# A change to a kernel

A Trainium2 kernel in raw Bass. Each change is traced through the code before it is run; then its result is given, and at the end why.

## The inputs

From the reference program:

~~~python
kernel_name = 'mk_decoder_preln_d1_seqx_r4_64c6d7'
~~~

The reference program's inputs, by name, type and shape:

~~~text
x: float32 [4, 512, 512]
itok_BxS_13_99985: int32 [4, 512]
ctx_2048: float32 [4, 512, 512]
L0_attn_Wq: float32 [512, 512]
L0_attn_bq: float32 [512]
L0_attn_Wk: float32 [512, 512]
L0_attn_bk: float32 [512]
L0_attn_Wv: float32 [512, 512]
L0_attn_bv: float32 [512]
L0_attn_Wo: float32 [512, 512]
L0_attn_bo: float32 [512]
L0_ffn_w_gate: float32 [2048, 512]
L0_ffn_w_up: float32 [2048, 512]
L0_ffn_w_down: float32 [512, 2048]
L0_ffn_ln_weight: float32 [2048]
~~~

## The kernel

This version passes the check below. Parts that the changes do not touch are left out, as marked.

~~~python
from contextlib import ExitStack
import numpy as np
import concourse.bass as bass
from concourse import mybir
F32, F32R, BF16, I32 = mybir.dt.float32, mybir.dt.float32r, mybir.dt.bfloat16, mybir.dt.int32
ALU, ACT, AX = mybir.AluOpType, mybir.ActivationFunctionType, mybir.AxisListType
P = 128
BATCH, SEQ, D = 4, 512, 512
TOK = BATCH * SEQ
HEADS, HD = 16, 32
GH = P // HD
HG = HEADS // GH
DK = D // P
TT = SEQ // P
# ... lines 15 to 20 left out
EXPERTS, VOCAB = 4, 25000
IDS_PER_EXPERT = VOCAB // EXPERTS
IDS = TOK // P
ROUTED_TILES = TOK // P + EXPERTS - 1
RING = 4
STEP_LOOPS = (ROUTED_TILES - 1 - 3) // RING
ROUTE_COUNTED, ROUTE_STEPS = 10, 32
F = 2048
FK, FC = F // P, 4
CHK = F // FC
TILES = TOK // P
FFN_LOOPS = (TILES - 1 - 3) // RING
WCHUNKS = 4
CHUNK = D * F // P // WCHUNKS
PIECES = 2 * WCHUNKS
QMAX, Q_EPS, RMS_EPS = 127.0, 1e-5, 1e-6
ROUND = 1.5 * 2.0 ** 23
def attention_phase(nc, io, x1, slot_tokens, sh):
    xin = io["x"]
    with ExitStack() as ctx:
        def sb(name, shape, dt=F32):
            return ctx.enter_context(nc.sbuf_tensor(name, shape, dt))
        def ps(name, shape, dt=F32):
            return ctx.enter_context(nc.psum_tensor(name, shape, dt))
        def sem(name):
            return ctx.enter_context(nc.semaphore(name))
        ident, rows, expert_of = sh["ident"], sh["rows"], sh["expert_of"]
        xn, v_next = sh["xn"], sh["v_next"]
        w_hi = {n: sb(f"w{n}_hi", [P, DK, D], F32R) for n in "qkvo"}
        w_lo = {n: sb(f"w{n}_lo", [P, DK, D], F32R) for n in "qkvo"}
        bq_sb, bk_sb = sb("bq_sb", [P, HG]), sb("bk_sb", [P, HG])
        bv_sb, bo_sb = sb("bv_sb", [P, D]), sb("bo_sb", [P, D])
# ... lines 53 to 59 left out
        xT_hi, xT_lo = sb("xT_hi", [P, DK, SEQ], F32R), sb("xT_lo", [P, DK, SEQ], F32R)
        v_sb = sb("v_sb", [P, TT, D])
        qk_parts = sb("qk_parts", [P, 4, SEQ], F32R)
        qk_stack = [sb(f"qk_stack{i}", [KST, GH, 2, SEQ], F32R) for i in range(2)]
# ... lines 64 to 67 left out
        probs = sb("probs", [P, 2, GH, SEQ])
        probsT = sb("probsT", [P, 2, GH * P])
        rinv_T = sb("rinv_T", [P, SEQ])
        attn = sb("attn", [P, SEQ])
        aT_hi, aT_lo = sb("aT_hi", [P, HG, SEQ], F32R), sb("aT_lo", [P, HG, SEQ], F32R)
        xres = sb("xres", [P, TT, D])
# ... lines 74 to 81 left out
        before = sb("before", [P, P])
# ... lines 83 to 97 left out
        no_token = sb("no_token", [P, ROUTED_TILES], I32)
        tile_no = sb("tile_no", [P, ROUTED_TILES], I32)
        tile_no_f = sb("tile_no_f", [P, ROUTED_TILES])
        reached = sb("reached", [P, EXPERTS - 1, ROUTED_TILES])
        expert_f = sb("expert_f", [P, ROUTED_TILES])
        s_ps = ps("s_ps", [P, GH, SEQ])
        pT_ps = ps("pT_ps", [P, 2, GH * P])
        pv_ps = ps("pv_ps", [P, SEQ])
        side_ps = ps("side_ps", [P, SEQ])
        w_loaded = {n: sem(f"w{n}_loaded") for n in "qkvo"}
        bias_loaded, biases_ready = sem("bias_loaded"), sem("biases_ready")
        consts_ready, w_hi_ready, w_lo_ready = sem("consts_ready"), sem("w_hi_ready"), sem("w_lo_ready")
        x_loaded, xres_loaded, x1_stored = sem("x_loaded"), sem("xres_loaded"), sem("x1_stored")
# ... lines 111 to 113 left out
        side_done, side_hi, side_left = sem("side_done"), sem("side_hi"), sem("side_left")
        v_moved, experts_loaded = sem("v_moved"), sem("experts_loaded")
        piece_loaded, piece_done = sem("piece_loaded"), sem("piece_done")
# ... lines 117 to 148 left out
        ROUND_SIDES = "K2 Q3 K3 X0 X1 X2 X3 V0 Q0 K0 V1 V2 V3 Q1 K1 O0 O1 O2 O3 Q2".split()
        def nth(b, name, kinds="XQKVO"):
            ahead = [n for n in AHEAD if n[0] in kinds]
            in_round = [n for n in ROUND_SIDES if n[0] in kinds]
            if isinstance(b, int) and b < 0:
                return ahead.index(name) + 1
            return b * len(in_round) + (len(ahead) + in_round.index(name) + 1)
        def nth_in(b, g, name, kinds="XQKVO"):
            if g == 0 and name == "Q2":
                return nth(b, "K2", kinds) - 1
            return nth(b if g else -1, name, kinds)
# ... lines 160 to 176 left out
        def carried(g, last):
            mine = ("K2", "Q3", "K3") if last and g else AHEAD + ROUND_SIDES
            return lambda qt: [s if s and s[0] in mine else None for s in sides_of(g, qt)]
        STACK_INC = 16 * 3 * GH
        stage = {"q": probs[:, 0], "k": probs[:, 1], "v": v_next, "o": xres}
        with nc.Block() as block:
            @block.sync
            def _(sp):
                sp.dma_start(tid[:], io["tid"].rearrange("(p t) one -> p (t one)", p=P)).then_inc(ids_loaded, 16)
                sp.dma_start(xn[:], xin[0:SEQ, :].rearrange("(t p) d -> p t d", p=P)).then_inc(x_loaded, 16)
# ... lines 187 to 191 left out
                for t, n in ((bv_sb, "bv"), (bo_sb, "bo")):
                    sp.dma_start(t[:], io[n].to_broadcast([P, D])).then_inc(bias_loaded, 16)
                def stack(b, g, k_number):
                    sp.wait_ge(side_left, k_number)
                    for part, (q_part, k_part) in enumerate(((0, 2), (1, 2), (0, 3))):
                        for h in range(GH):
                            sp.dma_start(qk_stack[g % 2][HD * part:HD * part + HD, h, :, :].bitcast(F32),
                                         qk_parts[HD * h:HD * h + HD, q_part:k_part + 1:k_part - q_part, :].bitcast(F32))\
                                .then_inc(stacked[g % 2], 16)
                sp.wait_ge(route_consts, 6)
                sp.dma_start(slot_tokens.rearrange("(p s) one -> p (s one)", p=P), no_token[:]).then_inc(list_cleared, 16)
# ... lines 203 to 219 stand in the diff
                            .then_inc(x_loaded, 16)
                    else:
                        sp.wait_ge(side_left, nth(b, "K2") - 1)
                        sp.wait_ge(v_moved, BATCH - 1)
                        for e, buffer in enumerate((xn, v_next)):
                            sp.dma_start(buffer[:], io["c"][e].rearrange("(k p) n -> p k n", p=P)).then_inc(experts_loaded, 16)
                    for g, name in ((2, "K2"), (3, "K3"), (4, "K0"), (5, "K1")):
                        if not last or g < HG:
                            stack(b, g, nth(b, name))
                        if not last:
                            for n in (2 * g - 3, 2 * g - 2):
                                if n < PIECES:
                                    load_piece(b, n)
                    if not last:
# ... lines 234 to 239 stand in the diff
                sp.dma_start(rows[:], slot_tokens.rearrange("(p s) one -> p (s one)", p=P)).then_inc(list_loaded, 16)
                batch(BATCH - 1, True)
                for t in range(TT):
                    sp.wait_ge(x1_ready, t + 1)
                    sp.dma_start(x1[(BATCH - 1) * SEQ + t * P:(BATCH - 1) * SEQ + t * P + P, :], xres[:, t, :]).then_inc(x1_stored, 16)
                sp.wait_ge(x1_stored, (BATCH - 1 + TT) * 16)
                sp.wait_ge(list_loaded, 16)
                sp.wait_ge(experts_loaded, 32)
            @block.gpsimd
            def _(pool):
                nc.gpsimd.memset(ident[:], 0.0).then_inc(consts_ready, 1)
# ... lines 251 to 263 left out
                nc.gpsimd.iota(tile_no[:], pattern=[[1, ROUTED_TILES]], base=0, channel_multiplier=0).then_inc(route_consts, 1)
# ... lines 265 to 280 left out
                def split(b, g):
                    pool.wait_ge(attn_ready, b * HG + g + 1)
                    if g == HG:
                        pool.wait_ge(side_left, nth(b, "O3"))
                    nc.gpsimd.tensor_tensor(aT_hi[:, g % HG, :], attn[:], one_col[:].to_broadcast([P, SEQ]), ALU.mult)\
# ... lines 286 to 293 left out
                for t in range(IDS):
                    nc.gpsimd.indirect_dma_start(slot_tokens, bass.IndirectOffsetOnAxis(slot_at[:, t:t + 1], 0),
# ... lines 296 to 298 left out
                def batch(b, last):
                    for g in range(1, HG if last else HG + 1):
                        if g == 1:
                            pool.wait_ge(xres_loaded, (b + 1) * 16)
# ... lines 303 to 307 left out
                        if g == 1:
                            nc.gpsimd.tensor_tensor(xres[:], xres[:], bo_sb[:].unsqueeze(1).to_broadcast([P, TT, D]), ALU.add)\
# ... lines 310 to 314 left out
            def _(act):
# ... lines 316 to 320 left out
                def x_hi(r, t, bank):
                    act.wait_ge(side_done, nth(r, f"X{t}"))
# ... lines 323 to 334 left out
                for i, n in enumerate("kvo"):
                    weight_hi(i + 1, n)
                    if n == "k":
                        act.wait_ge(biases_ready, 1)
                        qk_hi(0, 0, "Q", nth(-1, "Q0"))
                qk_hi(0, 0, "K", nth(-1, "K0"))
                qk_hi(0, 1, "Q", nth(-1, "Q1"))
# ... lines 342 to 351 left out
                def unit(b, g, qt, last):
# ... lines 353 to 374 left out
                    if g and not last and qt in (0, TT - 1):
                        n = 2 * (g - 1) + qt // (TT - 1)
                        act.wait_ge(piece_loaded, b * (16 * PIECES) + 16 * n + 16)
                        nc.scalar.activation(w_piece[:], w_piece[:], ACT.Abs,
                                             accum_out=abs_sum[:, n, bass.ds(b, 1)]).then_inc(piece_done, 1)
# ... lines 380 to 391 left out
            def _(dve):
# ... lines 393 to 403 left out
                def weight_lo(i, n):
                    dve.wait_ge(w_hi_ready, i + 1)
                    nc.vector.scalar_tensor_tensor(w_lo[n][:], stage[n][:], SCALE if n == "q" else 1.0,
                                                   w_hi[n][:].bitcast(F32), ALU.mult, ALU.subtract).then_inc(w_lo_ready, 1)
                def x_lo(r, t, bank):
                    dve.wait_ge(side_hi, nth(r, f"X{t}", "XQK"))
                    nc.vector.tensor_tensor(xT_lo[:, :, t * P:t * P + P], bank.rearrange("p (k c) -> p k c", k=DK),
                                            xT_hi[:, :, t * P:t * P + P].bitcast(F32), ALU.subtract).then_inc(side_left, 1)
                def qk_lo(g, n, hi_number):
                    j = "QK".index(n)
                    dve.wait_ge(side_hi, hi_number)
                    nc.vector.scalar_tensor_tensor(qk_parts[:, 2 * j + 1, :], side_ps[:], (bq_sb, bk_sb)[j][:, g % HG:g % HG + 1],
                                                   qk_parts[:, 2 * j, :].bitcast(F32), ALU.add, ALU.subtract)\
                        .then_inc(side_left, 1)
                def v_of(r, t, bank, out):
                    dve.wait_ge(side_done, nth(r, f"V{t}"))
                    nc.vector.tensor_tensor(out[:, t, :], bank, bv_sb[:], ALU.add).then_inc(side_left, 1)
                def x1_of(b, t, bank, done):
                    dve.wait_ge(bo_added, b + 1)
                    nc.vector.tensor_tensor(xres[:, t, :], bank, xres[:, t, :], ALU.add).then_inc(done, 1)
# ... lines 424 to 455 left out
                qk_lo(0, "Q", nth(-1, "Q0", "XQK"))
                weight_lo(2, "v")
                qk_lo(0, "K", nth(-1, "K0", "XQK"))
# ... lines 459 to 474 left out
                then(nc.vector.scalar_tensor_tensor(slot_at[:], slot_row[:], float(ROUTED_TILES), slot_tile[:], ALU.mult, ALU.add))
# ... lines 476 to 482 left out
                qk_lo(1, "Q", nth(-1, "Q1", "XQK"))
# ... lines 484 to 503 left out
                def unit(b, g, qt, last):
# ... lines 505 to 509 left out
                    def side(name, r):
# ... lines 511 to 513 left out
                        else:
                            dve.wait_ge(side_done, nth(r, name))
                            x1_of(b, t, side_ps[:], side_left)
                    if qt == TT - 1:
                        invert(b, g)
                    if qt == 0 and g:
                        attn_of(b, g - 1)
                        if g == HG:
                            dve.wait_ge(side_left, nth(b, "V3"))
# ... lines 523 to 574 left out
            def _(pe):
# ... lines 576 to 597 left out
                def side(b, number, name, blocks_):
                    if blocks_[0] == 0:
                        pe.wait_ge(side_left, number - 1)
# ... lines 601 to 610 left out
                def scores(b, g, qt, s):
# ... lines 612 to 616 left out
                    if (g, qt) == (0, 0):
                        pe.wait_ge(side_left, nth(-1, "V3"))
                    else:
                        pe.wait_ge(exp_done, units_before(b, g, qt) * GH - GH + 2 * s + 2)
                    for h in (2 * s, 2 * s + 1):
                        q = st[:, h, 0, qt * P:qt * P + P]
                        last = nc.tensor.matmul(s_ps[:, h, at:width(qt)], q, st[:, h, 1, kts[0] * P:SEQ],
# ... lines 624 to 667 left out
                def unit(b, g, qt, last):
# ... lines 669 to 679 left out
                    for k in range(SLOTS):
                        if k + 1 < SLOTS:
                            transpose_slot(b, g, qt, k + 1)
                        if sides[k]:
                            side(b, nth(b if g else -1, sides[k][0]), *sides[k])
# ... lines 685 to 692 left out
                pe.wait_ge(side_left, nth(-1, "X3"))
                whole = list(range(DK))
                pe.wait_ge(w_lo_ready, 1)
                project("Q0", side_ps[:], whole).then_inc(side_done, 1)
                pe.wait_ge(w_lo_ready, 2)
                pe.wait_ge(side_left, nth(-1, "Q0"))
                project("K0", side_ps[:], whole).then_inc(side_done, 1)
                pe.wait_ge(w_lo_ready, 3)
                for t in range(TT):
                    project(f"V{t}", s_ps[:, t, :], whole).then_inc(side_done, 1)
                pe.wait_ge(side_left, nth(-1, "K0"))
                project("Q1", side_ps[:], whole).then_inc(side_done, 1)
                pe.wait_ge(w_lo_ready, 4)
# ... lines 706 to 724 left out
def expert_phase(nc, io, x1, x2, sh):
    with ExitStack() as ctx:
        def sb(name, shape, dt=F32):
            return ctx.enter_context(nc.sbuf_tensor(name, shape, dt))
        def ps(name, shape, dt=F32):
            return ctx.enter_context(nc.psum_tensor(name, shape, dt))
        def sem(name):
            return ctx.enter_context(nc.semaphore(name))
        ident, rows, expert_of = sh["ident"], sh["rows"], sh["expert_of"]
        c_hi = sb("c_hi", [P, EXPERTS * DK, D], F32R)
        c_lo = sb("c_lo", [P, EXPERTS * DK, D], F32R)
        w_tern, w_mean = sh["w_tern"], sh["w_mean"]
        w_stage = sb("w_stage", [P, WCHUNKS, CHUNK])
        assert CHUNK == DK * D
# ... lines 739 to 744 left out
        xg = sb("xg", [P, RING, D])
        x2_sb = sb("x2_sb", [P, RING, D])
# ... lines 747 to 749 left out
        xn = sb("e_xn", [P, 2, D])
        xT_hi, xT_lo = sb("e_xT_hi", [P, DK, P], F32R), sb("e_xT_lo", [P, DK, P], F32R)
        gate = sb("gate", [P, D])
        act_sb = sb("act_sb", [P, D])
        aT_hi, aT_lo = sb("e_aT_hi", [P, DK, P], F32R), sb("e_aT_lo", [P, DK, P], F32R)
        xT_ps = ps("e_xT_ps", [P, DK, P])
        z_ps = ps("e_z_ps", [P, D])
        aT_ps = ps("e_aT_ps", [P, DK, P])
        y_ps = ps("e_y_ps", [P, D])
        sum_ps = ps("sum_ps", [P, 3])
        c_loaded = {e: sem(f"c_loaded{e}") for e in range(2, EXPERTS)}
# ... lines 761 to 768 stand in the diff
        z_ready, gate_ready, a_ready = sem("z_ready"), sem("gate_ready"), sem("a_ready")
        a_transposed, aT_hi_ready, aT_lo_ready = sem("a_transposed"), sem("aT_hi_ready"), sem("aT_lo_ready")
        y_ready, x2_ready = sem("y_ready"), sem("x2_ready")
        w_loaded = [sem(f"fw_loaded{c}") for c in range(WCHUNKS)]
        row_summed, all_summed, mean_ready = sem("row_summed"), sem("all_summed"), sem("mean_ready")
        scales_ready, w_scaled = sem("scales_ready"), sem("w_scaled")
        w_shifted, w_clipped, w_ready = sem("w_shifted"), sem("w_clipped"), sem("w_ready")
        def run_steps(engine, step):
            step(0, 0, None, None)
            with engine.Fori(0, STEP_LOOPS) as w:
                for j in range(RING):
                    step(w * RING + (1 + j), (1 + j) % RING, w, j)
            for s in range(1 + STEP_LOOPS * RING, ROUTED_TILES):
# ... lines 782 to 789 stand in the diff
            @block.sync
            def _(sp):
                for e in range(2, EXPERTS):
                    sp.dma_start(c_stage[e], io["c"][e].rearrange("(k p) n -> p k n", p=P)).then_inc(c_loaded[e], 16)
                def load_weight(w, c):
                    sp.dma_start(w_stage[:, c, :], io["w_ffn"][bass.ds(w * WCHUNKS + c, 1), :, :].rearrange("one p n -> p (one n)"))\
                        .then_inc(w_loaded[c], 16)
                for c in range(WCHUNKS):
                    sp.wait_ge(c_lo_ready, (3 + c) * DK if c < 2 else EXPERTS * DK)
                    load_weight(0, c)
                with sp.Fori(0, STEP_LOOPS - 1) as w:
                    for c in range(WCHUNKS):
                        sp.wait_ge(w_clipped, w * WCHUNKS + (c + 1))
                        load_weight(w + 1, c)
            @block.gpsimd
            def _(pool):
                nc.gpsimd.memset(minus_half[:], -0.5).then_inc(consts, 1)
                nc.gpsimd.memset(plus_round[:], ROUND).then_inc(consts, 1)
                nc.gpsimd.memset(e_ones[:], 1.0).then_inc(consts, 1)
# ... lines 809 to 826 stand in the diff
                    nc.gpsimd.tensor_tensor(rstd[:, h:h + 1], var_eps[:, h:h + 1], minus_half[:], ALU.pow).then_inc(rstd_ready, 1)
                last_row = nc.gpsimd.to_reg(TOK - 1)
                for s in range(3):
                    pool.wait_ge(ring_cleared, s + 1)
                    gather_index(s, s)
                    pool.wait_ge(from_idx_ready, s + 1)
                    gather(s, s)
                for s in range(2):
                    rstd_of(s, s)
                pool.wait_ge(ring_cleared, RING)
                def step(s, m, w, j):
# ... lines 838 to 841 left out
                    if inside(s - 1):
                        pool.wait_ge(to_idx_ready, s)
                        pool.wait_ge(x2_ready, s)
                    if inside(s + 3):
                        pool.wait_ge(from_idx_ready, s + 4)
                    if inside(s + 2):
                        rstd_of(s + 2, (m + 2) % RING)
                    if inside(s - 1):
                        scatter(s - 1, (m - 1) % RING)
                    if inside(s + 3):
                        gather(s + 3, (m + 3) % RING)
                run_steps(pool, step)
                scatter_index(ROUTED_TILES - 1, (ROUTED_TILES - 1) % RING)
                pool.wait_ge(to_idx_ready, ROUTED_TILES)
# ... lines 856 to 862 stand in the diff
                def expert_hi(e):
                    if e >= 2:
                        act.wait_ge(c_loaded[e], 16)
                    nc.scalar.activation(c_hi[:, e * DK:e * DK + DK, :], c_stage[e], ACT.Identity).then_inc(c_hi_ready, 1)
                def xT_hi_of(s):
                    act.wait_ge(xn_transposed, s + 1)
                    nc.scalar.activation(xT_hi[:], xT_ps[:], ACT.Identity).then_inc(xT_hi_ready, 1)
                def shift(w, c):
                    act.wait_ge(w_loaded[c], w * 16 + 16)
                    act.wait_ge(w_scaled, w + 1)
                    nc.scalar.activation(w_stage[:, c, :], w_stage[:, c, :], ACT.Identity, scale=scale_now[:], bias=plus_round[:])\
                        .then_inc(w_shifted, 1)
# ... lines 875 to 884 left out
                        xT_hi_of(s + 1)
                    if j is not None:
                        shift(w, j)
                    act.wait_ge(a_transposed, s + 1)
                    nc.scalar.activation(aT_hi[:], aT_ps[:], ACT.Identity).then_inc(aT_hi_ready, 1)
                run_steps(act, step)
            @block.vector
            def _(dve):
                def expert_lo(e):
                    dve.wait_ge(c_hi_ready, e + 1)
                    nc.vector.tensor_tensor(c_lo[:, e * DK:e * DK + DK, :], c_stage[e],
# ... lines 896 to 902 stand in the diff
                    nc.vector.bn_aggr(bn_mv[:, h, :], bn_st[:, h, :]).then_inc(stats_done, 1)
                    dve.wait_ge(stats_done, s + 1)
                    nc.vector.tensor_scalar(var_eps[:, h:h + 1], bn_mv[:, h, 1:2], LN_EPS, None, ALU.add).then_inc(eps_added, 1)
                def normalize(s, m):
                    h = m % 2
                    dve.wait_ge(rstd_ready, s + 1)
                    nc.vector.tensor_scalar(xn[:, h, :], xg[:, m, :], bn_mv[:, h, 0:1], rstd[:, h:h + 1],
                                            ALU.subtract, ALU.mult).then_inc(xn_ready, 1)
                def xT_lo_of(s):
                    dve.wait_ge(xT_hi_ready, s + 1)
# ... lines 913 to 923 stand in the diff
                    dve.wait_ge(w_shifted, w * WCHUNKS + c + 1)
                    nc.vector.tensor_scalar(tern, w_stage[:, c, :], -ROUND, 1.0, ALU.add, ALU.min).then_inc(w_clipped, 1)
                    dve.wait_ge(w_clipped, w * WCHUNKS + c + 1)
                    nc.vector.tensor_scalar(tern, tern, -1.0, None, ALU.max).then_inc(w_ready, 1)
                for m in (0, 1, 2, 3):
                    nc.vector.memset(xg[:, m, :], 0.0).then_inc(ring_cleared, 1)
                dve.wait_ge(consts, 3)
                nc.vector.tensor_reduce(abs_row[:], abs_sum[:].rearrange("p n w -> p w n"), AX.X, ALU.add).then_inc(row_summed, 1)
                for e in range(EXPERTS - 1):
                    expert_lo(e)
                for s in range(2):
# ... lines 935 to 941 left out
                nc.vector.tensor_scalar(w_mean[:], sum_ps[:], 1.0 / (D * F), Q_EPS, ALU.mult, ALU.max).then_inc(mean_ready, 1)
# ... lines 943 to 966 left out
                x2_of(ROUTED_TILES - 1, (ROUTED_TILES - 1) % RING)
                dve.wait_ge(w_ready, 3 * WCHUNKS)
            @block.tensor
            def _(pe):
# ... lines 971 to 974 left out
                    last.then_inc(xn_transposed, 1)
                def weights_of(s):
                    return nc.tensor.value_load(expert_of[0:1, one(s)], min_val=0, max_val=(EXPERTS - 1) * DK)
                def expert_product(out, hi, lo, first):
                    n = 0
                    for k in range(DK):
                        at = bass.ds(first + k, 1)
                        for lt, r in ((hi, c_hi), (hi, c_lo), (lo, c_hi)):
                            last = nc.tensor.matmul(out, lt[:, k, :], r[:, at, :], start=(n == 0), stop=(n == 3 * DK - 1))
                            n += 1
                    return last
# ... lines 986 to 993 stand in the diff
                nc.tensor.matmul(sum_ps[:], e_ones[:], abs_row[:], start=True, stop=True).then_inc(all_summed, 1)
                transpose_x(0, 0)
                def step(s, m, w, j):
                    first = weights_of(s)
                    pe.wait_ge(c_lo_ready, first + DK)
                    pe.wait_ge(xT_lo_ready, s + 1)
                    if inside(s - 1):
                        pe.wait_ge(a_ready, s)
                    expert_product(z_ps[:], xT_hi, xT_lo, first).then_inc(z_ready, 1)
                    if inside(s + 1):
                        transpose_x(s + 1, (m + 1) % RING)
# ... lines 1005 to 1011 left out
                y_of(ROUTED_TILES - 1)
def ffn_phase(nc, io, x2, y, sh):
    with ExitStack() as ctx:
        def sb(name, shape, dt=F32):
            return ctx.enter_context(nc.sbuf_tensor(name, shape, dt))
        def ps(name, shape, dt=F32):
            return ctx.enter_context(nc.psum_tensor(name, shape, dt))
        def sem(name):
            return ctx.enter_context(nc.semaphore(name))
        w_mean = sh["w_mean"]
        gate_w, up_w, down_w = (sh["w_tern"][:, w * WCHUNKS:w * WCHUNKS + WCHUNKS, :].rearrange("p c n -> p (c n)")
                                .rearrange("p (k n) -> p k n", k=k) for w, k in enumerate((DK, DK, FK)))
        ident = sb("f_ident", [P, P], BF16)
        minus_half = sb("f_minus_half", [P, 1])
# ... lines 1026 to 1032 stand in the diff
        x_max, x_max127, x_inv = sb("x_max", [P, 1]), sb("x_max127", [P, 1]), sb("x_inv", [P, 1])
        gu_scale = sb("gu_scale", [P, 2, 2])
        xq_big = sb("xq_big", [P, D])
        xq = sb("xq", [P, D], BF16)
        xqT = sb("xqT", [P, DK, P], BF16)
        gate = sb("f_gate", [P, 2, CHK])
        h = sb("h", [P, 2, FC, CHK])
        sq_junk = sb("sq_junk", [P, CHK], BF16)
        h_sq = sb("h_sq", [P, 2, FC])
        hw = sb("hw", [P, 2, FC, CHK])
        hw_max = sb("hw_max", [P, 2, FC])
        h_ss, h_var, h_rms = sb("h_ss", [P, 1]), sb("h_var", [P, 1]), sb("h_rms", [P, 1])
        h_top, h_max, h_inv, h_mul = sb("h_top", [P, 1]), sb("h_max", [P, 1]), sb("h_inv", [P, 1]), sb("h_mul", [P, 1])
        y_scale = sb("y_scale", [P, 2])
# ... lines 1047 to 1053 left out
        y_ps = ps("f_y_ps", [P, D])
# ... lines 1055 to 1057 left out
        y_stored = [sem(f"y_stored{m}") for m in range(RING)]
# ... lines 1059 to 1063 left out
        gate_ready, h_ready, sq_ready = sem("f_gate_ready"), sem("h_ready"), sem("sq_ready")
        hw_ready, hw_max_ready = sem("hw_ready"), sem("hw_max_ready")
        ss_ready, h_var_ready, rms_ready = sem("ss_ready"), sem("h_var_ready"), sem("rms_ready")
        hq_step, hq_big_ready, hq_ready = sem("hq_step"), sem("hq_big_ready"), sem("hq_ready")
        h_transposed, hqT_ready = sem("h_transposed"), sem("hqT_ready")
        y_summed, y_ready = sem("y_summed"), sem("f_y_ready")
        def run_steps(engine, step):
            step(0, 0)
            with engine.Fori(0, FFN_LOOPS) as i:
                for j in range(RING):
                    step(i * RING + (1 + j), (1 + j) % RING)
            for t in range(1 + FFN_LOOPS * RING, TILES):
                step(t, t % RING)
        def inside(t):
            return not isinstance(t, int) or 0 <= t < TILES
        def turns(t, m):
            return (t - m) * (16 // RING)
        with nc.Block() as block:
            @block.sync
# ... lines 1083 to 1093 stand in the diff
                def step(t, m):
                    if inside(t - 1):
                        store_y(t - 1, (m - 1) % RING)
                    if inside(t + 3):
                        load_x(t + 3, (m + 3) % RING)
                run_steps(sp, step)
                store_y(TILES - 1, (TILES - 1) % RING)
                for m in range(RING):
                    sp.wait_ge(y_stored[m], 16 * len(range(m, TILES, RING)))
            @block.gpsimd
            def _(pool):
                nc.gpsimd.memset(minus_half[:], -0.5).then_inc(consts, 1)
# ... lines 1106 to 1109 left out
                                        pattern=[[-1, P]], channel_multiplier=1).then_inc(consts, 1)
                def rstd_of(t, m):
                    i = m % 2
                    pool.wait_ge(eps_added, t + 1)
                    nc.gpsimd.tensor_tensor(rstd[:, i:i + 1], var_eps[:, i:i + 1], minus_half[:], ALU.pow).then_inc(rstd_ready, 1)
                def rms_of(t):
                    pool.wait_ge(h_var_ready, t + 1)
                    nc.gpsimd.tensor_tensor(h_rms[:], h_var[:], minus_half[:], ALU.pow).then_inc(rms_ready, 1)
                for t in range(2):
                    rstd_of(t, t)
                pool.wait_ge(lnw_loaded, 16)
                def step(t, m):
# ... lines 1122 to 1129 stand in the diff
                    if inside(t + 2):
                        rstd_of(t + 2, (m + 2) % RING)
                run_steps(pool, step)
            @block.scalar
            def _(act):
                nc.scalar.preload_act_table(ACT.Silu)
                act.wait_ge(consts, 4)
                def xqT_of(t):
                    act.wait_ge(xq_transposed, t + 1)
                    nc.scalar.activation(xqT[:], xT_ps[:], ACT.Identity).then_inc(xqT_ready, 1)
# ... lines 1140 to 1147 stand in the diff
                    nc.scalar.activation(hqT[:, g * DK:g * DK + DK, :], hT_ps[g % 2][:, :, 0:P], ACT.Identity)\
                        .then_inc(hqT_ready, 1)
                def square(t, i, c):
# ... lines 1151 to 1158 stand in the diff
                    i = m % 2
                    if inside(t - 1):
                        unshift_h(t - 1, 0)
                    for c in range(FC):
                        act.wait_ge(gate_summed, t * FC + c + 1)
                        if c >= 2 or inside(t - 1):
                            act.wait_ge(h_ready, t * FC + c - 1)
                        nc.scalar.activation(gate[:, c % 2, :], gate_ps[c % 2][:], ACT.Silu, scale=gu_scale[:, i, 0:1])\
                            .then_inc(gate_ready, 1)
                        if c == 0 and inside(t - 1):
                            unshift_h(t - 1, 1)
# ... lines 1170 to 1173 left out
                    square(t, i, FC - 1)
                    if inside(t - 1):
                        hqT_of(t - 1, FC - 1)
# ... lines 1177 to 1181 left out
                for g in range(FC):
                    hqT_of(TILES - 1, g)
            @block.vector
            def _(dve):
                def stats_of(t, m):
                    i = m % 2
                    dve.wait_ge(x_loaded[m], turns(t, m) + 16)
                    nc.vector.bn_stats(bn_st[:, i, :], xt[:, m, :]).then_inc(stats_step, 1)
# ... lines 1190 to 1195 left out
                def normalize_x(t, m):
                    i = m % 2
                    dve.wait_ge(rstd_ready, t + 1)
                    nc.vector.tensor_scalar(xn[:], xt[:, m, :], bn_mv[:, i, 0:1], rstd[:, i:i + 1],
# ... lines 1200 to 1204 left out
                def quantize_x(t, m):
# ... lines 1206 to 1209 left out
                    dve.wait_ge(xq_step, at + 3)
                    nc.vector.reciprocal(x_inv[:], x_max127[:]).then_inc(xq_step, 1)
                    if inside(t - 2):
                        dve.wait_ge(gate_ready, (t - 1) * FC)
                    nc.vector.tensor_scalar(gu_scale[:, i, :], w_mean[:, 0:2], x_max127[:], None, ALU.mult).then_inc(xq_step, 1)
                    dve.wait_ge(xq_step, at + 5)
                    nc.vector.tensor_scalar(xq_big[:], xn[:], x_inv[:], ROUND, ALU.mult, ALU.add).then_inc(xq_step, 1)
                    dve.wait_ge(xq_step, at + 6)
                    if inside(t - 1):
                        dve.wait_ge(xq_transposed, t)
                    nc.vector.tensor_scalar(xq[:], xq_big[:], -ROUND, None, ALU.add).then_inc(xq_ready, 1)
# ... lines 1221 to 1229 stand in the diff
                    dve.wait_ge(hw_ready, t * FC + c + 1)
                    nc.vector.tensor_reduce(hw_max[:, i, c:c + 1], hw[:, i, c, :], AX.X, ALU.max, apply_absolute_value=True)\
                        .then_inc(hw_max_ready, 1)
                def sum_squares(t, i):
                    dve.wait_ge(sq_ready, (t + 1) * FC)
                    nc.vector.tensor_reduce(h_ss[:], h_sq[:, i, :], AX.X, ALU.add).then_inc(ss_ready, 1)
                    dve.wait_ge(ss_ready, t + 1)
                    if inside(t - 1):
                        dve.wait_ge(rms_ready, t)
                    nc.vector.tensor_scalar(h_var[:], h_ss[:], 1.0 / F, RMS_EPS, ALU.mult, ALU.add).then_inc(h_var_ready, 1)
                def quantize_h(t, i):
                    HQ_STEPS = 5
                    at = t * HQ_STEPS
                    dve.wait_ge(hw_max_ready, (t + 1) * FC)
# ... lines 1244 to 1248 left out
                    nc.vector.reciprocal(h_inv[:], h_max[:]).then_inc(hq_step, 1)
                    nc.vector.tensor_scalar(y_scale[:, i:i + 1], h_max[:], w_mean[:, 2:3], 1.0 / QMAX, ALU.mult, ALU.mult)\
                        .then_inc(hq_step, 1)
                    dve.wait_ge(hq_step, at + 4)
                    nc.vector.tensor_scalar(h_mul[:], h_inv[:], h_rms[:], QMAX, ALU.mult, ALU.mult).then_inc(hq_step, 1)
                    dve.wait_ge(hq_step, at + 5)
                    if inside(t - 1):
                        dve.wait_ge(hq_ready, t * 2)
                    for half in range(2):
                        cols = slice(half * F // 2, half * F // 2 + F // 2)
                        nc.vector.tensor_scalar(hq_big[:, cols], hw[:, i].rearrange("p c n -> p (c n)")[:, cols], h_mul[:], ROUND,
# ... lines 1260 to 1268 stand in the diff
                    dve.wait_ge(stats_step, t + 1)
                    variance_of(t, t)
                normalize_x(0, 0)
                top_of_x(0)
                quantize_x(0, 0)
                def step(t, m):
                    i = m % 2
                    ahead = inside(t + 1)
                    hidden(t, i, 0)
                    if ahead:
                        normalize_x(t + 1, (m + 1) % RING)
# ... lines 1280 to 1302 left out
            def _(pe):
# ... lines 1304 to 1309 left out
                def gate_up(t, c):
# ... lines 1311 to 1313 left out
                    if c >= 2 or inside(t - 1):
                        pe.wait_ge(h_ready, t * FC + c - 1)
                    for out, weights, done in ((gate_ps[c % 2], gate_w, gate_summed), (up_ps[c % 2], up_w, up_summed)):
                        for k in range(DK):
                            last = nc.tensor.matmul(out[:], xqT[:, k, :], weights[:, k, cols], start=(k == 0), stop=(k == DK - 1))
                        last.then_inc(done, 1)
                def transpose_h(t, g):
                    if g % 2 == 0:
                        pe.wait_ge(hq_ready, t * 2 + g // 2 + 1)
                    if g >= 2:
                        pe.wait_ge(hqT_ready, t * FC + g - 1)
                    for k in range(DK):
                        f = (g * DK + k) * P
                        last = nc.tensor.transpose(hT_ps[g % 2][:, k, 0:P], hq[:, f:f + P], ident[:])
# ... lines 1328 to 1341 stand in the diff
                        down(t, g)
                transpose_x(0)
                def step(t, m):
                    before = inside(t - 1)
                    for c in range(FC):
                        gate_up(t, c)
                        if before and c:
                            transpose_h(t - 1, c - 1)
                    if before:
                        down(t - 1, 0)
                        transpose_h(t - 1, FC - 1)
# ... lines 1353 to 1360 left out
def program(nc, io, y):
    x1 = nc.dram_tensor("x1", [TOK, D], F32, kind="Internal").ap()
    x2 = nc.dram_tensor("x2", [TOK, D], F32, kind="Internal").ap()
    slot_tokens = nc.dram_tensor("slot_tokens", [ROUTED_TILES * P, 1], I32, kind="Internal").ap()
    with ExitStack() as ctx:
        sh = {"ident": ctx.enter_context(nc.sbuf_tensor("ident", [P, P], F32)),
              "rows": ctx.enter_context(nc.sbuf_tensor("rows", [P, ROUTED_TILES], I32)),
              "abs_sum": ctx.enter_context(nc.sbuf_tensor("abs_sum", [P, PIECES, 3], F32)),
              "xn": ctx.enter_context(nc.sbuf_tensor("xn", [P, TT, D], F32)),
              "v_next": ctx.enter_context(nc.sbuf_tensor("v_next", [P, TT, D], F32)),
              "expert_of": ctx.enter_context(nc.sbuf_tensor("expert_of", [P, ROUTED_TILES], I32))}
        attention_phase(nc, io, x1, slot_tokens, sh)
        sh["w_tern"] = ctx.enter_context(nc.sbuf_tensor("w_tern", [P, 3 * WCHUNKS, CHUNK], BF16))
# ... lines 1374 to 1376 left out
def kernel(x, itok_BxS_13_99985, ctx_2048, L0_attn_Wq, L0_attn_bq, L0_attn_Wk, L0_attn_bk, L0_attn_Wv, L0_attn_bv,
# ... lines 1378 to 1384 left out
    def chunks(w):
        w = np.asarray(w).T
        parts = w.reshape(WCHUNKS, -1, P, w.shape[1]).transpose(0, 2, 1, 3)
        return np.ascontiguousarray(parts.reshape(WCHUNKS, P, CHUNK))
    ins = {
        "x": np.ascontiguousarray(np.asarray(x).reshape(TOK, D)),
# ... lines 1391 to 1394 left out
        "bv": np.asarray(L0_attn_bv).reshape(1, D), "bo": np.asarray(L0_attn_bo).reshape(1, D),
# ... lines 1396 to 1399 left out
    io = {name: nc.dram_tensor(name, list(a.shape), mybir.dt.from_np(a.dtype), kind="ExternalInput").ap()
          for name, a in ins.items()}
    y = nc.dram_tensor("y", [TOK, D], F32, kind="ExternalOutput").ap()
# ... lines 1403 to 1405 left out
~~~

## The check

Each version is built for the chip and then run in the instruction-level simulator with its race detector on. The run must end, and the outputs must be finite and agree with the reference within bounds. A version can fail by a data race, a semaphore race, a deadlock, NaN or inf, wrong values, a read of memory that it has not written, or a refusal by the build. The simulator fills memory that was never written with NaN and refuses most reads of bytes that still belong to an earlier tile. The race detector takes semaphore waits and drains, with what follows from them, as order. Queue order serves between TensorE's matmuls and transposes, except in the row-tile case below; on another engine it does not order a compute instruction's write after an earlier compute instruction's read, whatever the distance. It also counts as data races, when nothing orders them, two engines on one PSUM bank and 32-partition quadrant, reads included; two matmuls from different row tiles of one tiling mode into one bank and quadrant; and two Pool instructions in which different Q7 cores both read or both write the same 16 partitions, the cores being counted from each operand's start partition. A wait on an engine's compute instruction covers its earlier compute instructions. Most reads of SBUF or PSUM bytes last written under another tensor's name are refused, padding included.

## Change 1, to the kernel above

~~~diff
--- before.py
+++ after.py
@@ -203,17 +203,19 @@
                 stack(0, 0, nth(-1, "K0"))
                 stack(0, 1, nth(-1, "K1"))
                 def load_piece(b, n):
-                    sp.wait_ge(piece_done, b * PIECES + n)
+                    if n:
+                        sp.wait_ge(piece_done, b * PIECES + n)
+                    else:
+                        sp.wait_ge(side_left, nth(b, "K2") - 1)
                     cols = slice(n % 2 * CHUNK // 2, n % 2 * CHUNK // 2 + CHUNK // 2)
                     sp.dma_start(w_piece[:], io["w_ffn"][bass.ds(b * WCHUNKS + n // 2, 1), :, cols].rearrange("one p n -> p (one n)"))\
                         .then_inc(piece_loaded, 16)
+                def load_residual(b):
+                    sp.dma_start(xres[:], xin[bass.ds(b * SEQ, SEQ), :].rearrange("(t p) d -> p t d", p=P))\
+                        .then_inc(xres_loaded, 16)
                 def batch(b, last):
                     if not last:
                         load_piece(b, 0)
-                    sp.wait_ge(w_lo_ready, 4)
-                    sp.wait_ge(x1_stored, b * 16)
-                    sp.dma_start(xres[:], xin[bass.ds(b * SEQ, SEQ), :].rearrange("(t p) d -> p t d", p=P))\
-                        .then_inc(xres_loaded, 16)
                     if not last:
                         sp.wait_ge(side_left, nth(b, "K2") - 1)
                         sp.dma_start(xn[:], xin[bass.ds((b + 1) * SEQ, SEQ), :].rearrange("(t p) d -> p t d", p=P))\
@@ -234,6 +236,10 @@
                         sp.wait_ge(side_left, nth(b, "O3"))
                         sp.dma_start(x1[bass.ds(b * SEQ, SEQ), :].rearrange("(t p) d -> p t d", p=P), xres[:])\
                             .then_inc(x1_stored, 16)
+                        sp.wait_ge(x1_stored, (b + 1) * 16)
+                        load_residual(b + 1)
+                sp.wait_ge(w_lo_ready, 4)
+                load_residual(0)
                 with sp.Fori(0, BATCH - 1) as b:
                     batch(b, False)
                 sp.wait_ge(list_written, 16 * IDS)
@@ -761,8 +767,7 @@
         consts, ring_cleared = sem("e_consts"), sem("ring_cleared")
         c_hi_ready, c_lo_ready = sem("c_hi_ready"), sem("c_lo_ready")
         from_idx_ready, to_idx_ready = sem("from_idx_ready"), sem("to_idx_ready")
-        gathered = [sem(f"gathered{m}") for m in range(RING)]
-        scattered = [sem(f"scattered{m}") for m in range(RING)]
+        rows_moved = [sem(f"rows_moved{m}") for m in range(RING)]
         stats_step, stats_done = sem("e_stats_step"), sem("e_stats_done")
         eps_added, rstd_ready, xn_ready = sem("e_eps_added"), sem("e_rstd_ready"), sem("e_xn_ready")
         xn_transposed, xT_hi_ready, xT_lo_ready = sem("e_xn_transposed"), sem("e_xT_hi_ready"), sem("e_xT_lo_ready")
@@ -782,8 +787,8 @@
                 step(s, s % RING, None, None)
         def inside(s):
             return not isinstance(s, int) or 0 <= s < ROUTED_TILES
-        def turns(s, m):
-            return (s - m) * (16 // RING)
+        def rows_there(s, m):
+            return (s - m) * (32 // RING) + 16
         def one(s):
             return bass.ds(s, 1)
         with nc.Block() as block:
@@ -809,18 +814,17 @@
                 pool.wait_ge(consts, 3)
                 def gather_index(s, m):
                     if inside(s - RING):
-                        pool.wait_ge(gathered[m], turns(s, m))
+                        pool.wait_ge(rows_moved[m], rows_there(s - RING, m))
                     nc.gpsimd.tensor_copy(from_idx[:, m:m + 1], rows[:, one(s)]).then_inc(from_idx_ready, 1)
                 def gather(s, m):
                     nc.gpsimd.indirect_dma_start(xg[:, m, :], None, x1, bass.IndirectOffsetOnAxis(from_idx[:, m:m + 1], 0),
-                                                 bounds_check=last_row, oob_is_err=False).then_inc(gathered[m], 16)
+                                                 bounds_check=last_row, oob_is_err=False).then_inc(rows_moved[m], 16)
                 def scatter_index(s, m):
-                    if inside(s - RING):
-                        pool.wait_ge(scattered[m], turns(s, m))
+                    pool.wait_ge(rows_moved[m], rows_there(s, m))
                     nc.gpsimd.tensor_copy(to_idx[:, m:m + 1], rows[:, one(s)]).then_inc(to_idx_ready, 1)
                 def scatter(s, m):
                     nc.gpsimd.indirect_dma_start(x2, bass.IndirectOffsetOnAxis(to_idx[:, m:m + 1], 0), x2_sb[:, m, :], None,
-                                                 bounds_check=last_row, oob_is_err=False).then_inc(scattered[m], 16)
+                                                 bounds_check=last_row, oob_is_err=False).then_inc(rows_moved[m], 16)
                 def rstd_of(s, m):
                     h = m % 2
                     pool.wait_ge(eps_added, s + 1)
@@ -856,7 +860,7 @@
                 pool.wait_ge(x2_ready, ROUTED_TILES)
                 scatter(ROUTED_TILES - 1, (ROUTED_TILES - 1) % RING)
                 for m in range(RING):
-                    pool.wait_ge(scattered[m], 16 * len(range(m, ROUTED_TILES, RING)))
+                    pool.wait_ge(rows_moved[m], 32 * len(range(m, ROUTED_TILES, RING)))
             @block.scalar
             def _(act):
                 nc.scalar.preload_act_table(ACT.Silu)
@@ -896,7 +900,7 @@
                                             c_hi[:, e * DK:e * DK + DK, :].bitcast(F32), ALU.subtract).then_inc(c_lo_ready, DK)
                 def stats_of(s, m):
                     h = m % 2
-                    dve.wait_ge(gathered[m], turns(s, m) + 16)
+                    dve.wait_ge(rows_moved[m], rows_there(s, m))
                     nc.vector.bn_stats(bn_st[:, h, :], xg[:, m, :]).then_inc(stats_step, 1)
                 def variance_of(s, m):
                     h = m % 2
@@ -913,11 +917,8 @@
                     nc.vector.tensor_tensor(xT_lo[:], xT_ps[:], xT_hi[:].bitcast(F32), ALU.subtract).then_inc(xT_lo_ready, 1)
                 def x2_of(s, m):
                     dve.wait_ge(y_ready, s + 1)
-                    if inside(s - RING):
-                        dve.wait_ge(scattered[m], turns(s, m))
                     nc.vector.tensor_tensor(x2_sb[:, m, :], y_ps[:], xg[:, m, :], ALU.add).then_inc(x2_ready, 1)
                 def scale_of(w):
-                    dve.wait_ge(w_shifted, w * WCHUNKS)
                     nc.vector.tensor_scalar(scale_now[:], w_scale[:, bass.ds(w, 1)], 1.0, None, ALU.mult).then_inc(w_scaled, 1)
                 def clip(w, c):
                     tern = w_tern[:, bass.ds(w * WCHUNKS + c, 1), :].rearrange("p one n -> p (one n)")
@@ -986,8 +987,6 @@
                 def y_of(s):
                     first = weights_of(s)
                     pe.wait_ge(aT_lo_ready, s + 1)
-                    if inside(s - 1):
-                        pe.wait_ge(x2_ready, s)
                     expert_product(y_ps[:], aT_hi, aT_lo, first).then_inc(y_ready, 1)
                 pe.wait_ge(consts, 3)
                 pe.wait_ge(row_summed, 1)
@@ -1026,7 +1025,6 @@
         minus_magic = sb("minus_magic", [P, 1])
         ln_w = sb("ln_w_sb", [P, F])
         xt = sb("xt", [P, RING, D])
-        y_sb = sb("y_sb", [P, RING, D])
         bn_st, bn_mv = sb("f_bn_st", [P, 2, 6]), sb("f_bn_mv", [P, 2, 2])
         var_eps, rstd = sb("f_var_eps", [P, 2]), sb("f_rstd", [P, 2])
         xn = sb("f_xn", [P, D])
@@ -1083,11 +1081,11 @@
             def _(sp):
                 def load_x(t, m):
                     if inside(t - RING):
-                        sp.wait_ge(y_ready, t - RING + 1)
+                        sp.wait_ge(y_stored[m], turns(t, m))
                     sp.dma_start(xt[:, m, :], x2[bass.ds(t * P, P), :]).then_inc(x_loaded[m], 16)
                 def store_y(t, m):
                     sp.wait_ge(y_ready, t + 1)
-                    sp.dma_start(y[bass.ds(t * P, P), :], y_sb[:, m, :]).then_inc(y_stored[m], 16)
+                    sp.dma_start(y[bass.ds(t * P, P), :], xt[:, m, :]).then_inc(y_stored[m], 16)
                 for t in range(3):
                     load_x(t, t)
                 sp.dma_start(ln_w[:], io["ln_w"].to_broadcast([P, F])).then_inc(lnw_loaded, 16)
@@ -1122,8 +1120,6 @@
                     i = m % 2
                     for c in range(FC):
                         pool.wait_ge(h_ready, t * FC + c + 1)
-                        if inside(t - 2):
-                            pool.wait_ge(hq_big_ready, (t - 1) * 2)
                         nc.gpsimd.tensor_tensor(hw[:, i, c, :], h[:, i, c, :], ln_w[:, c * CHK:c * CHK + CHK], ALU.mult)\
                             .then_inc(hw_ready, 1)
                     rms_of(t)
@@ -1140,8 +1136,6 @@
                 def unshift_h(t, half):
                     cols = slice(half * F // 2, half * F // 2 + F // 2)
                     act.wait_ge(hq_big_ready, t * 2 + half + 1)
-                    if inside(t - 1):
-                        act.wait_ge(h_transposed, t * FC)
                     nc.scalar.activation(hq[:, cols], hq_big[:, cols], ACT.Identity, bias=minus_magic[:]).then_inc(hq_ready, 1)
                 def hqT_of(t, g):
                     act.wait_ge(h_transposed, t * FC + g + 1)
@@ -1151,8 +1145,6 @@
                     act.wait_ge(h_ready, t * FC + c + 1)
                     if c or inside(t - 1):
                         act.wait_ge(sq_ready, t * FC + c)
-                    if c == 0 and inside(t - 2):
-                        act.wait_ge(ss_ready, t - 1)
                     nc.scalar.activation(sq_junk[:], h[:, i, c, :], ACT.Square, accum_out=h_sq[:, i, c:c + 1]).then_inc(sq_ready, 1)
                 xqT_of(0)
                 def step(t, m):
@@ -1221,9 +1213,6 @@
                 def hidden(t, i, c):
                     dve.wait_ge(gate_ready, t * FC + c + 1)
                     dve.wait_ge(up_summed, t * FC + c + 1)
-                    if c == 0 and inside(t - 2):
-                        dve.wait_ge(hw_ready, (t - 1) * FC)
-                        dve.wait_ge(sq_ready, (t - 1) * FC)
                     nc.vector.scalar_tensor_tensor(h[:, i, c, :], up_ps[c % 2][:], gu_scale[:, i, 1:2], gate[:, c % 2, :],
                                                    ALU.mult, ALU.mult).then_inc(h_ready, 1)
                 def top_of(t, i, c):
@@ -1260,9 +1249,7 @@
                                                 ALU.mult, ALU.add).then_inc(hq_big_ready, 1)
                 def y_of(t, m):
                     dve.wait_ge(y_summed, t + 1)
-                    if inside(t - RING):
-                        dve.wait_ge(y_stored[m], turns(t, m))
-                    nc.vector.scalar_tensor_tensor(y_sb[:, m, :], y_ps[:], y_scale[:, m % 2:m % 2 + 1], xt[:, m, :],
+                    nc.vector.scalar_tensor_tensor(xt[:, m, :], y_ps[:], y_scale[:, m % 2:m % 2 + 1], xt[:, m, :],
                                                    ALU.mult, ALU.add).then_inc(y_ready, 1)
                 for t in range(2):
                     stats_of(t, t)
@@ -1328,14 +1315,13 @@
                     last.then_inc(h_transposed, 1)
                 def down(t, g):
                     pe.wait_ge(hqT_ready, t * FC + g + 1)
-                    if g == 0 and inside(t - 1):
-                        pe.wait_ge(y_ready, t)
                     for k in range(g * DK, g * DK + DK):
                         last = nc.tensor.matmul(y_ps[:], hqT[:, k, :], down_w[:, k, :], start=(k == 0), stop=(k == FK - 1))
                     if g == FC - 1:
                         last.then_inc(y_summed, 1)
                 def product_down(t):
                     transpose_h(t, 0)
+                    pe.wait_ge(y_ready, t)
                     for g in range(FC):
                         if g + 1 < FC:
                             transpose_h(t, g + 1)
~~~

### Trace

1. Hunks, in order.
- sync, attention: `load_piece(b, 0)` waits on `side_left` instead of `piece_done` (w_piece). The xres load moves into `load_residual`, issued once before the loop and then at each trip's end.
- Expert semaphores: `gathered` and `scattered` merge into `rows_moved[m]`. `rows_there(s, m) = (s - m) * 8 + 16`.
- Pool gather/scatter and their index copies, the final Pool wait and DVE `stats_of` use the new counts.
- DVE `x2_of` loses its scattered wait; `scale_of` loses `w_shifted`. PE `y_of` loses `x2_ready` (y_ps).
- FFN: `y_sb` goes and y is written into xt; `load_x` waits on `y_stored[m]`.
- FFN waits removed: Pool hw on `hq_big_ready`; `unshift_h` on `h_transposed`; `square` on `ss_ready`; `hidden` on `hw_ready` and `sq_ready`; DVE `y_of` on `y_stored`; `down` on `y_ready`, with a wait added in `product_down`.

2. Residual. Before the loop come `w_lo_ready >= 4` and load 0, which frees xres from its Wo staging role. In trip b: wait for O3's `side_left`, store xres, wait `x1_stored >= (b+1)*16`, load b+1. Trip 0 loads 1, trip 1 loads 2, trip 2 loads 3, so `xres_loaded` ends at 64, matching Pool's `(b + 1) * 16`. The final wait (3+4)*16 counts three loop stores and four tile stores. No load precedes its store's completion. Closed.

3. Does `side_left >= nth(b,"K2") - 1` cover the Abs of the previous trip's piece 7? SP's last `piece_done` wait in trip b-1 is for n = 7, value (b-1)*8+7, which covers piece 6 only. Piece 7 is read by ACT in unit g = 4, qt = 3 (n = 2*3+1). The new count is b*20 + len(AHEAD), that is, through Q2 of round b-1. Q2's `side_left` comes from DVE after ACT's `side_hi`. If ACT issues Q2's hi part after the Abs of unit (4,3), the Abs is covered; if before, w_piece is raced.
The ACT unit lines are left out. One printed line bears on it: `nth_in` returns `nth(b, "K2", kinds) - 1` for g == 0 and name Q2, with general b. A g = 0 unit runs only for batch 0, and there `nth(-1, "Q2")` would serve if AHEAD ends in Q2. The general b fits a side carried out of group 4 and finished at the start of (b, 1, 0), counted there as group 0. In that reading Q2's hi part follows the Abs on ACT, and the wait covers it. This is support and not proof.
Could the wait deadlock? ACT's Abs of piece 0 is in unit (1,0), near its end. Q2's hi part then precedes it, so `side_left` can rise without piece 0. In trip 0 the count is all of AHEAD, and the xn load already needs that same count.

4. `rows_moved`. Slot 0: gather 0 brings 16. Step 1 issues scatter(0) and gather(4) with no wait between, so both are in flight on one semaphore. The Trainium skill's DMA page warns that two DMAs in flight on one semaphore can meet a wait early. The waits placed are: stats_of(4) at (4-0)*8+16 = 48, gather_index(8) at 48, scatter_index(4) at 48. 48 is the sum of 16, 16 and 16, so every outstanding increment is needed, and no wait stands at 32. Before scatter(0) only gather 0 can raise the semaphore, so 16 is unambiguous. Nothing new joins before 48 has been met, since scatter(4) follows scatter_index(4). For s = 9, m = 1: 80 = gathers 1, 5, 9 and scatters 1, 5. Last, s = 18, m = 2: 144 is five gathers and four scatters, and the end wait 32*5 = 160 takes the final scatter. Slot 3 has s = 3, 7, 11, 15: 128 at the end. Closed.

5. Buffers there. gather_index(s+4) needs the gather of s landed: waited. scatter_index(s) overwrites to_idx, needing scatter(s-4): in the same full sum. `x2_of(s)` overwrites x2_sb[m]: DVE's own earlier stats_of(s) waited for the sum that includes scatter(s-4). gather(s+3) overwrites xg of s-1 behind `x2_ready >= s`. Closed.

6. `scale_of(w)` overwrites scale_now, which shift(w-1, 3) reads. DVE's clip(w-1, 3) waits `w_shifted >= (w-1)*4+4 = 4w`. ACT runs shift(w, j) in step j; the call lines on DVE are left out, but clips of trip w-1 can only be followed by scale_of(w) if both stay in their trips. Nothing printed speaks against it.

7. PE `y_of(s)` overwrites y_ps, read by x2_of(s-1). It waits `aT_lo_ready >= s+1`. x2_of(18) and y_of(18) stand after the loops, so both lag a step: x2_of(s-1) belongs to DVE step s, as does aT_lo of s. With x2_of(s-1) ahead of aT_lo(s) the wait covers it. That order is in lines left out, a second open place.

8. xt in place. y_of(t) reads and writes the same elements in one instruction. Earlier DVE reads of xt (bn_stats, normalize_x) need more than queue order: `y_summed >= t+1` follows PE down(t), which follows xqT and hence `xq_ready` of t, after those reads. Covered. Load 4 waits y_stored[0] >= 16; load 9, slot 1, waits 32; load 15, slot 3, waits 48. Each is preceded on SP by store_y of the same slot, so no deadlock. y_of needs no `y_stored` wait, since its tile was loaded after that store.

9. FFN double buffers. hidden(t) overwrites h of t-2: DVE's `hw_ready` wait for c = 3 and sum_squares(t-2), which waited `sq_ready >= (t-1)*4`, come earlier. Pool's hw(t) waits `h_ready` of hidden(t, c), behind quantize_h(t-2) on DVE. square(t) waits on the same `h_ready`, behind sum_squares(t-2). These lag at most one step, since ACT unshifts t-1 at the start of step t. Covered.

10. `unshift_h(t)` runs in ACT step t+1; step t contained hqT_of(t-1, 3), waiting `h_transposed >= (t-1)*4+4 = 4t`. That is the removed value. For t = 15 it runs after the loops, behind hqT_of(14, 3). Closed.

11. `down(t-1, 0)` in PE step t overwrites y_ps, read by y_of(t-2). PE finished down(t-2, 3) in step t-1, so y_of(t-2) belongs to DVE step t-1. Before down, gate_up(t, 3) waits `h_ready >= 4t+2`, hidden(t, 1), later on DVE. In the tail no gate_up follows, and `pe.wait_ge(y_ready, t)` with t = 15 takes its place; y_of(14) depends only on PE step 15, so it is reachable.

12. Weighing. Every removal with printed evidence is implied by another wait. The riskiest access is the w_piece load of piece 0 against the Abs of piece 7, resting on Q2 being carried into the next unit, as `nth_in` suggests. The next is y_ps in the expert phase. If either order is the other way, a data race results. A pass is the more likely forecast.

Verdict before the run: it passes the check (chance of passing: 66 in 100).

### Result

The version passed the check.

## Why change 1 passed

A near version failed with a data race:

~~~text
PsumBankConflict: PSUM bank conflict (core 0): PE WRITE(f_y_ps) and the earlier DVE READ(f_y_ps) both use PSUM bank 7, partitions 0-31, and nothing orders them: the earlier instruction is DVE instruction #1109 and engine PE is only synchronized with DVE instructions through #1108.
[cut]
~~~

From that version to this one:

~~~diff
--- before.py
+++ after.py
@@ -1322,4 +1322,5 @@
                 def product_down(t):
                     transpose_h(t, 0)
+                    pe.wait_ge(y_ready, t)
                     for g in range(FC):
                         if g + 1 < FC:
~~~

The riskiest spot is the tail. Inside the loops, `down(t-1, 0)` overwrites `y_ps` after `gate_up(t, FC - 1)` has waited `h_ready >= 4t + 2`, which is `hidden(t, 1)`. By the trace's reading (the DVE step is partly left out), that comes behind `y_of(t-2)` on DVE. No further `gate_up` stands between `down(14, FC - 1)` and the last product, so `pe.wait_ge(y_ready, t)` in `product_down` orders PE behind the previous tile's `y_of`. With tile 15 it asks for 15, so `y_of(14)` has finished reading `y_ps`.

The near version lacks exactly that line. Its message names a PE write and an earlier DVE read of `f_y_ps` in bank 7, partitions 0-31. PE is synchronized through DVE #1108, while the read is #1109.

The read is likely that of `y_of(14)`. PE's remaining link to DVE, `hqT_ready`, goes through ACT's `unshift_h` to `hq_big_ready`. The numbers fit a `y_of` issued just after the last `quantize_h`, one instruction too late for that chain.

The rule comes from the message and from the Trainium skill's PSUM page: two engines must not be on one bank and quadrant unordered. The page describes a TensorE write beside a VectorE read as a hardware collision.

The trace in hindsight. The forecast was right. Step 11 decided it: it separated the loop, covered by `h_ready`, from the tail, where `pe.wait_ge(y_ready, t)` replaces the removed wait. The near run confirms that this line is needed. 

Step 3 (piece 7's Abs before piece 0's load), step 6 (`scale_now`) and step 7 (expert `y_ps`) rested on left-out lines. The pass settles these doubts for the checker, without showing which lines give the order. Step 12 ranked steps 3 and 7 above the tail, the one place a run shows to break. The sums in step 4 recount: 48, 80, 144, and finally 160 or 128. Step 11 did not say that `hqT_ready` still leads back to DVE and falls short.

To carry over. When a PSUM reuse wait is dropped because another wait before the overwrite in the pipelined step implies it, check the final product outside the loop separately, where that implying wait may be absent.
